# A change to a kernel

A Trainium2 kernel in raw Bass. Each change is traced through the code before it is run; then its result is given, and at the end why.

## The inputs

From the reference program:

~~~python
kernel_name = 'mk_flamingo_gated_d1_seqx_r4_1186a5'
~~~

The reference program's inputs, by name, type and shape:

~~~text
x: float32 [32, 256, 256]
ctx_2048: float32 [32, 77, 512]
g_xattn: float32 [1]
g_ffn: float32 [1]
L0_xattn_Wq: float32 [256, 1024]
L0_xattn_Wkv: float32 [512, 2048]
L0_xattn_null_kv: float32 [2, 64]
L0_xattn_Wout: float32 [1024, 256]
L0_xattn_ln_scale: float32 [256]
L0_xattn_ln_bias: float32 [256]
L0_ffn_Wr: float32 [256, 32]
L0_ffn_br: float32 [32]
L0_ffn_Wg_s: float32 [256, 128]
L0_ffn_bg_s: float32 [128]
L0_ffn_Wu_s: float32 [256, 128]
L0_ffn_bu_s: float32 [128]
L0_ffn_Wd_s: float32 [128, 256]
L0_ffn_bd_s: float32 [256]
L0_ffn_Wg: float32 [32, 256, 128]
L0_ffn_bg: float32 [32, 128]
L0_ffn_Wu: float32 [32, 256, 128]
L0_ffn_bu: float32 [32, 128]
L0_ffn_Wd: float32 [32, 128, 256]
L0_ffn_bd: float32 [32, 256]
~~~

## The kernel

This version passes the check below. Parts that the changes do not touch are left out, as marked.

~~~python
from collections import namedtuple
from contextlib import ExitStack
import concourse.bass as bass
from concourse import mybir
F32 = mybir.dt.float32
F32R = mybir.dt.float32r
I32 = mybir.dt.int32
U32 = mybir.dt.uint32
ACT = mybir.ActivationFunctionType
ALU = mybir.AluOpType
AX = mybir.AxisListType
P = 128
B, N, D = 32, 256, 256
M, CTX = 77, 512
J = M + 1
HEADS, DH = 16, 64
INNER = HEADS * DH
PAIRS = HEADS // 2
HP = PAIRS // 2
TT = N // P
DC, CC = D // P, CTX // P
T = B * N
SCALE = DH ** -0.5
LN_EPS, OUT_EPS = 1e-5, 1e-6
ROUTED, TOPK = 32, 8
I = 128
EW = 2 * DC * I + D
PACKED = EW + 2
LOWEST = -3.0e38
PAGE = 512
# ... lines 31 to 37 stand in the diff
DEPTH = 4
XT = 3
OWNERS = (5, 6)
LATE = (15, 12, 13, 14)
EARLY = DENSE - len(LATE)
SUMMED_FIRST = range(BATCHES * min(LATE), BATCHES * max(LATE))
ONES = slice(3 * ROUTED, 3 * ROUTED + 2)
CG, CBLOCKS = 8, 2
CGROUPS = B // CG
CROWS = CG * M
CBATCHES = CG // CBLOCKS
CCOLS = CROWS // CBLOCKS
CTILES = -(-CROWS // P)
CRING = ["K00", "K01", "C4"] + [f"K0{i}" for i in range(2, PAIRS)] + [f"K1{i}" for i in range(PAIRS)] + [
    "V00", "V01", "V10", "V11", "C0", "V20", "V21", "C1", "V30", "V31", "C2", "V40", "V41", "C3"]
CBANK = 8
PIECE, STAGES = 1024, 4
COLS = PIECE // CC
CTURN = -(-len(CRING) // CBANK) * CBANK
KPART = 2
KSLOTS = 3
VSLOTS = 2
RING = ["X", "N2", "Oa", "T0a", "Ob", "T1a", "L", "Q0", "T1b", "Q1", "PV0a", "PV0b", "T2a", "R", "T3a", "Q2", "T3b", "Q3",
        "PV1a", "PV1b"]
BANK = {"X": 1, "N2": 2, "Oa": 3, "T0a": 0, "Ob": 3, "T1a": 1, "L": 2, "Q0": 0, "T1b": 1, "Q1": 2, "PV0a": 1, "PV0b": 0, "R": 3,
        "T2a": 2, "T3a": 1, "Q2": 0, "T3b": 3, "Q3": 2, "PV1a": 1, "PV1b": 0}
NBANK = 4
EVICTED = [n for n in RING if n[0] not in "OLR"]
# ... lines 66 to 72 stand in the diff
         "over_shift", "cursor", "grown", "slot", "key", "page_end", "top_key", "kept"]
WEIGH = ["divisor", "affinity", "picked", "total", "total_safe", "total_inv", "weight"]
Stores = namedtuple("Stores", "x1 weights scattered x2 x2_ahead shared_split stack_placed")
Kept = namedtuple("Kept", "index weight of_key weighed summed")
Programs = namedtuple("Programs", "sync gpsimd scalar vector tensor")
def runs(name, b):
    if name in ("N2", "L", "R"):
        return 2 <= b <= B + 1
# ... lines 81 to 88 stand in the diff
    eng.matmul(out, left[0], right[0], start=start, stop=False)
    eng.matmul(out, left[1], right[0], start=False, stop=False)
    return eng.matmul(out, left[0], right[1], start=False, stop=stop)
def routed(name, b):
    return (b - 2) * len(ROUTE) + ROUTE.index(name) + 1
def weighted(name, batch):
    return batch * len(WEIGH) + WEIGH.index(name) + 1
def iterations(step):
    for b in range(-2, B + 2):
        step(b, b % 2, b // 2)
def counted(names, semaphore):
    left_out = [0]
    def skip():
        left_out[0] += 1
    def signal(instruction):
        instruction.then_inc(semaphore, 1 + left_out[0])
        left_out[0] = 0
    return skip, signal
def context_phase(nc, ctx, dram, ident, wq, wo, x_rows, norm, opened_by):
    def sb(name, shape, dt=F32):
        return ctx.enter_context(nc.sbuf_tensor(name, shape, dt))
    def sem(name):
        return ctx.enter_context(nc.semaphore(name))
    wkv = [sb(f"wkv_{s}", [P, CC, 2 * INNER], F32R) for s in "hl"]
    stage = [sb(f"stage{i}", [P, PIECE]) for i in range(STAGES - 1)] + [opened_by]
    rows = sb("ctx_rows", [P, CTILES, CTX])
    ctxT = [sb(f"ctxT_{s}", [P, CC, CROWS], F32R) for s in "hl"]
    keys = [[sb(f"keys{i}_{s}", [P, CBATCHES, KPART, 2 * J], F32R) for s in "hl"] for i in range(KSLOTS)]
    null_k = sb("null_k", [P, 1])
# ... lines 118 to 160 left out
    with nc.Block() as block:
        @block.sync
        def _(sp):
# ... lines 164 to 186 left out
            def step(g):
                for name in CRING:
                    if not made_in(name, g):
                        continue
                    if name[0] == "K" and int(name[2]) % KPART == KPART - 1:
                        i, unit = int(name[1]), key_unit(name, g)
                        first = int(name[2]) // KPART * KPART * 2 * J
                        sp.wait_ge(lo, at(CRING, name, g))
                        for out, tile in zip(keys_out, keys[unit % KSLOTS]):
                            sp.dma_start(out[:, g * CG + i * CBATCHES:g * CG + (i + 1) * CBATCHES, first:first + KPART * 2 * J],
# ... lines 197 to 224 left out
        def _(pool):
# ... lines 226 to 234 left out
            for g in range(CGROUPS):
# ... lines 236 to 242 left out
                pool.tensor_tensor(rstd, rstd, minus_half[:, 0:1].broadcast_to([P, CG * TT]), ALU.pow).then_inc(rstd_set, 1)
# ... lines 244 to 247 left out
        def _(act):
# ... lines 249 to 286 left out
            for slot in keys:
                for half, col in halves:
                    last = act.activation(slot[0][half, :, :, col + M], null_k[half, 0:1].unsqueeze(2).broadcast_to([DH, CBATCHES, KPART]), ACT.Copy)
# ... lines 290 to 296 left out
        def _(dve):
# ... lines 298 to 351 left out
            for slot in keys:
                for half, col in halves:
                    dve.tensor_tensor(slot[1][half, :, :, col + M], null_k[half, 0:1].unsqueeze(2).broadcast_to([DH, CBATCHES, KPART]),
# ... lines 355 to 391 left out
                            pe.wait_ge(w_lo, int(name[2]) * P // COLS + 1)
                        col = int(name[2]) * P
                        for c in range(CC):
                            last = split_product(pe, ps[:, 0:CCOLS], [w[:, c, col:col + P] for w in wkv],
                                                 [t[:, c, i * CCOLS:(i + 1) * CCOLS] for t in ctxT], c == 0, c == CC - 1)
                    else:
                        if name == "V00" and g == 0:
                            pe.wait_ge(w_lo, 2 * CC)
                        col = INNER + int(name[2]) * 512
                        for c in range(CC):
                            last = split_product(pe, ps[0:size(i), :], [t[:, c, i * P:i * P + size(i)] for t in ctxT],
                                                 [w[:, c, col:col + 512] for w in wkv], c == 0, c == CC - 1)
                    signal(last)
            pe.wait_ge(made, 2)
            for g in range(-1, CGROUPS):
                step(g)
def weight_views(w):
    return (w[:, 0:DC * I].rearrange("p (c i) -> p c i", c=DC), w[:, DC * I:2 * DC * I].rearrange("p (c i) -> p c i", c=DC),
            w[:, 2 * DC * I:EW])
def attention_phase(nc, ctx, across, dram, stores, ident, wq, wo, opened_by, rows, kept, ahead, norm):
    def sb(name, shape, dt=F32):
        return ctx.enter_context(nc.sbuf_tensor(name, shape, dt))
    def sem(name):
        return across.enter_context(nc.semaphore(name))
# ... lines 416 to 422 stand in the diff
    outT = [sb(f"outT_{s}", [P, PAIRS, N], F32R) for s in "hl"]
    minus_max = [sb(f"minus_max{u}", [P, PAIRS]) for u in range(UNITS)]
    row_sum = [sb(f"row_sum{u}", [P, PAIRS]) for u in range(UNITS)]
    row_inv = [sb(f"row_inv{u}", [P, PAIRS]) for u in range(UNITS)]
    stats = [None, *(sb(f"stats{i}", [P, TT, 6]) for i in (1, 2))]
    mean_var = [None, *(sb(f"mean_var{i}", [P, TT, 2]) for i in (1, 2))]
    minus_half = sb("minus_half", [P, TT])
    eps_col = [None, *(sb(f"eps_col{i}", [P, TT]) for i in (1, 2))]
    minus_mean = sb("minus_mean", [P, TT])
    var_eps = [None, *(sb(f"var_eps{i}", [P, TT]) for i in (1, 2))]
    rstd = [None, *(sb(f"rstd{i}", [P, TT]) for i in (1, 2))]
    shift = sb("shift", [P, TT])
    z = sb("z", [P, TT, D])
    x1 = [sb(f"x1_{i}", [P, TT, D]) for i in range(2)]
    x2T = [sb(f"x2T_{s}", [P, DC, N], F32R) for s in "hl"]
    router = sb("router_raw", [P, DC, ROUTED])
    router_w = sb("router_split", [P, DC, 2, ROUTED], F32R)
    router_bias = sb("router_bias", [P, ROUTED])
    shared = sb("shared", [P, EW])
    bias_rows = sb("bias_rows", [3 * ROUTED, D])
    shared_row = sb("shared_row", [1, D])
    shared_row_split = [sb(f"shared_row_{s}", [1, D], F32R) for s in "hl"]
    before = sb("before", [P, P], F32R)
    every = sb("every", [P, P], F32R)
# ... lines 447 to 469 left out
    over_shift = sb("over_shift", [P, TT, ROUTED])
    slot = sb("slot", [P, TT, ROUTED])
    key = sb("key", [P, TT, ROUTED])
    top_key = sb("top_key", [P, TT, TOPK])
    weight = [sb(f"weight{i}", [P, TT, ROUTED]) for i in range(BUFFERS)]
    kept_index, of_key = kept.index, kept.of_key
    grown = sb("grown", [P, ROUTED])
    x_in = sb("x_in", [P, TT, D])
    xn = sb("xn", [P, TT, D])
    xnT = [sb(f"xnT_{s}", [P, DC, N], F32R) for s in "hl"]
    kT = [sb(f"kT_{s}", [P, PAIRS, 2 * J], F32R) for s in "hl"]
    v_main = [sb(f"v_main{i}", [P, 2, PAIRS, P], F32R) for i in range(2)]
    v_rest = [sb(f"v_rest{i}", [P, 2, 2, HP, P], F32R) for i in range(2)]
    qT = [sb(f"qT_{s}", [P, PAIRS, N], F32R) for s in "hl"]
    exps = [sb(f"exps{i}", [P, PAIRS, J]) for i in range(2)]
    probs = [sb(f"probs{i}", [P, PAIRS * J]) for i in range(2)]
    pT = [sb(f"pT_{s}", [P, HP + 1, N], F32R) for s in "hl"]
    sim = [ctx.enter_context(nc.psum_tensor(f"sim{i}", [P, 2, 512], F32)) for i in range(2)]
    ring = [ctx.enter_context(nc.psum_tensor(f"ring{i}", [P, 512], F32)) for i in range(NBANK)]
    const_loaded, zeroed, made = sem("const_loaded"), sem("zeroed"), sem("made")
    null_loaded, null_hi, null_lo, null_placed = sem("null_v_loaded"), sem("null_v_hi"), sem("null_v_lo"), sem("null_v_placed")
    gate_ready, rows_ready = sem("gate_ready"), sem("rows_ready")
    x_loaded, res_loaded = sem("x_loaded"), sem("res_loaded")
    keys_loaded = sem("keys_loaded")
# ... lines 494 to 501 stand in the diff
    sim_full, max_done, exp_done = sem("sim_full"), sem("max_done"), sem("exp_done")
    inv_done, probs_ready = sem("inv_done"), sem("probs_ready")
    stats_done, aggregated, eps_done, rstd_done = (
        [None, *(sem(f"{n}{i}") for i in (1, 2))] for n in ("stats_done", "aggregated", "eps_done", "rstd_done"))
    negated, shift_done = sem("negated"), sem("shift_done")
    applied = [sem(f"applied{i}") for i in range(3)]
    biased, summed = sem("biased"), sem("summed")
    matched, weight_made = sem("matched"), sem("weight_made")
    x_tiles = dram["x"].rearrange("b (t p) d -> b p t d", p=P)
    x1_tiles = dram["x1"].rearrange("(b t p) d -> b p t d", t=TT, p=P)
    x2_cols = [dram[f"x2T_{s}"].rearrange("c p n -> p c n") for s in "hl"]
    weight_tiles = dram["weights"].rearrange("(b t p) e -> b p t e", t=TT, p=P)
    def main_values(batch, part, pair):
        return v_main[batch % 2][:, part, pair, :]
    def rest_values(batch, part, half, pair):
        return v_rest[batch % 2][0:PAIRS * REST, part, half, pair, :]
    def buffer(batch):
        return rows[batch % BUFFERS]
    def weights_by_key(batch):
        return weight[batch % BUFFERS][:, :, :].unsqueeze(2).broadcast_to([P, TT, TOPK, ROUTED])
    def bank_of(name, b):
        return BANK["R"] if b == B + 1 else BANK[name]
    def bank(name, b):
# ... lines 525 to 532 left out
        if name in ("T1b", "T3b"):
            return ps[0:PAIRS * REST, 0:N], [t[0:PAIRS * REST, HP, :] for t in pT]
        if name[0] == "T":
            tt = int(name[1]) % 2
            return ps[:, :].rearrange("p (h n) -> p h n", h=4), [t[:, 0:HP, tt * P:(tt + 1) * P] for t in pT]
        if name[0] == "Q":
            q = 2 * int(name[1])
            return by_two, [t[:, q:q + 2, :] for t in qT]
        q = HP * int(name[2]) + 2 * "ab".index(name[3])
        return by_two, [t[:, q:q + 2, :] for t in outT]
    def sync(sp, dense):
        def load_keys(batch):
            for part, name in zip(kT, ("keys_h", "keys_l")):
                sp.dma_start(part[:, :, :].rearrange("p q j -> p (q j)").bitcast(F32), dram[name][batch]).then_inc(keys_loaded, 16)
        def load_values(batch):
            of_batch = dram["values"][batch * M:(batch + 1) * M, :]
            by_pair = of_batch.rearrange("m (a s d) -> m a s d", s=2, d=DH)
            by_head = of_batch.rearrange("m (a h d) -> m a h d", h=PAIRS, d=DH)
            main = v_main[batch % 2][:, :, :, :].rearrange("p s q d -> p (s q) d")
            rest = v_rest[batch % 2][:, :, :, :, :].rearrange("p s f q d -> p (s f) q d")
            for s in range(2):
                sp.dma_start(main[s * DH:(s + 1) * DH, :, s * DH:(s + 1) * DH].bitcast(F32),
                             by_pair[0:DH, :, s, :]).then_inc(values_loaded[batch % 2], 16)
            for head in range(PAIRS):
# ... lines 557 to 573 stand in the diff
        sp.dma_start(scale_row[:, :], dram["ln_scale"].unsqueeze(0).broadcast_to([P, D])).then_inc(const_loaded, 16)
        sp.dma_start(bias_row[:, :], dram["ln_bias"].unsqueeze(0).broadcast_to([P, D])).then_inc(const_loaded, 16)
        sp.dma_start(router[:, :, :], dram["Wr"].rearrange("(c p) e -> p c e", p=P)).then_inc(const_loaded, 16)
        sp.dma_start(router_bias[:, :], dram["br"].unsqueeze(0).broadcast_to([P, ROUTED])).then_inc(const_loaded, 16)
        sp.dma_start(gate2[:, 0:1], dram["g_ffn"].unsqueeze(0).broadcast_to([P, 1])).then_inc(const_loaded, 16)
        def load_ahead():
            for dst, name in zip(weight_views(shared), ("Wg_s", "Wu_s", "Wd_s")):
                src = dram[name] if name == "Wd_s" else dram[name].rearrange("(c p) i -> p c i", p=P)
                sp.dma_start(dst, src).then_inc(ahead_loaded, 16)
            for i in range(3):
                sp.dma_start(bias_rows[i * ROUTED:(i + 1) * ROUTED, :], dram["bd"]).then_inc(ahead_loaded, 16)
            sp.dma_start(shared_row[:, :], dram["bd_s"].unsqueeze(0)).then_inc(ahead_loaded, 16)
            with nc.allow_non_contiguous_dma(reason="two columns of 128 elements"):
                for i, name in enumerate(("bg_s", "bu_s")):
                    sp.dma_start(ahead["shared_bias"][:, i:i + 1], dram[name].unsqueeze(1)).then_inc(ahead_loaded, 16)
        def store_weights(batch):
            sp.wait_ge(weight_made, weighted("weight", batch))
            sp.dma_start(weight_tiles[batch], weight[batch % BUFFERS][:, :, :]).then_inc(weights_stored[batch % BUFFERS], 16)
        def place_shared_row():
            sp.wait_ge(shared_row_ready, 1)
            sp.wait_ge(stack_cleared, 1)
            for i, part in enumerate(shared_row_split):
                sp.dma_start(ahead["bias_stack"][3 * ROUTED + i:3 * ROUTED + i + 1, :].bitcast(F32), part[:, :].bitcast(F32)).then_inc(stack_placed, 16)
        def step(b, par, h):
            if b == B - 2:
                load_ahead()
            if b == B - 1:
                sp.wait_ge(ring_full, nth(RING, "Q3", B - 2))
                sp.wait_ge(x2_stored, 32 * (B - 3))
                for i, tile in enumerate(xT_ahead(wq)):
                    for cols, part in zip(x2_cols, tile):
                        sp.dma_start(part[:, :, :].bitcast(F32), cols[:, :, i * PAGE:(i + 1) * PAGE]).then_inc(x2_ahead, 16)
# ... lines 606 to 612 stand in the diff
                elif b >= 1:
                    sp.wait_ge(ring_full, nth(RING, "PV1b", b - 1))
                load_values(b + 1)
            if b == -1:
                sp.wait_ge(null_lo, 1)
                for v in v_rest:
                    rest = v[:, :, :, :, :].rearrange("p s f q d -> p (s f) q d")
# ... lines 620 to 626 stand in the diff
            if 2 <= b <= B + 1:
                sp.wait_ge(ring_lo, nth(EVICTED, "N2", b))
                for cols, part in zip(x2_cols, x2T):
                    sp.dma_start(cols[:, :, (b - 2) * N:(b - 1) * N], part[:, :, :].bitcast(F32)).then_inc(x2_stored, 16)
            if 3 <= b <= B + 1:
                store_weights(b - 3)
            if 0 <= b <= B - 1:
# ... lines 634 to 640 stand in the diff
                place_shared_row()
# ... lines 642 to 648 stand in the diff
                next(dense)
                next(dense)
            if b == B:
                next(dense)
        iterations(step)
        store_weights(B - 1)
        for _ in dense:
            pass
    def gpsimd(pool, dense):
        pool.memset(minus_half[:, :], -0.5).then_inc(made, 1)
        for i, eps in ((1, OUT_EPS), (2, LN_EPS)):
            pool.memset(eps_col[i][:, :], eps).then_inc(made, 1)
        pool.wait_ge(made, 3)
        def prepare():
            for t in (*(v[:, :, :, :].rearrange("p s q d -> p (s q d)") for v in v_main),
# ... lines 664 to 670 stand in the diff
            pool.wait_ge(routing_set, 1)
            pool.affine_select(out=triangle[:, :], in_=triangle[:, :], compare_op=ALU.is_gt, fill=0.0, base=0,
                               pattern=[[1, P]], channel_multiplier=-1).then_inc(routing_set, 1)
            pool.wait_ge(routing_set, 2)
            pool.tensor_copy(before[:, :], triangle[:, :]).then_inc(routing_set, 1)
            pool.memset(every[:, :].bitcast(F32), 1.0).then_inc(routing_set, 1)
            pool.memset(ones[:, :], 1.0).then_inc(routing_set, 1)
            pool.memset(cursor[:, :], 0.0).then_inc(routing_set, 1)
            pool.memset(page_end[:, :], 0.0).then_inc(routing_set, 1)
            pool.memset(page[1][:, :], -1.0).then_inc(routing_set, 1)
        def make_rstd(i, batch):
            pool.wait_ge(aggregated[i], batch + 1)
            pool.tensor_tensor(var_eps[i][:, :], mean_var[i][:, :, 1], eps_col[i][:, :], ALU.add).then_inc(eps_done[i], 1)
            pool.wait_ge(eps_done[i], batch + 1)
            pool.tensor_tensor(rstd[i][:, :], var_eps[i][:, :], minus_half[:, :], ALU.pow).then_inc(rstd_done[i], 1)
            if i == 2:
                pool.tensor_scalar(minus_mean[:, :], mean_var[i][:, :, 0], -1.0, None, ALU.mult).then_inc(negated, 1)
                pool.wait_ge(negated, batch + 1)
                pool.wait_ge(rstd_done[i], batch + 1)
                pool.tensor_tensor(shift[:, :], minus_mean[:, :], rstd[i][:, :], ALU.mult).then_inc(shift_done, 1)
        def scatter(b, picks):
            batch = b - 3
            for k in picks:
                at = batch * TT * TOPK + k
                pool.indirect_dma_start(dram["pages"], bass.IndirectOffsetOnAxis(ap=kept_index[:, at:at + 1].bitcast(U32), axis=0),
                                        buffer(batch)[:, k // TOPK, :], None).then_inc(scattered[batch % BUFFERS], 16)
        def weigh(batch):
            pool.wait_ge(matched, batch + 1)
            pool.wait_ge(weight_made, weighted("weight", batch))
            pool.tensor_tensor(of_key[:, :, :, :], of_key[:, :, :, :], weights_by_key(batch), ALU.mult).then_inc(kept.weighed, 1)
        def step(b, par, h):
# ... lines 702 to 709 stand in the diff
            if 3 <= b <= B:
                weigh(b - 3)
            if 1 <= b <= B:
                pool.wait_ge(res_loaded, 16 * b)
                if b == 1:
                    pool.wait_ge(rows_ready, 2)
                if b >= 3:
                    pool.wait_ge(x1_stored[1 - par], 16 * (h - 1 + par))
                    pool.wait_ge(applied[2], b - 2)
                pool.tensor_tensor(x1[1 - par][:, :, :], x_res[:, :, :], bias_row[:, :].unsqueeze(1).broadcast_to([P, TT, D]),
                                   ALU.add).then_inc(biased, 1)
            if scatters:
# ... lines 722 to 729 stand in the diff
            if b == B:
                next(dense)
                scatter(b, range(4, TT * TOPK))
            if scatters:
                scatter(b, range(8, 12))
            if 1 <= b <= B:
                make_rstd(2, b - 1)
            if b == B:
                pool.wait_ge(route_made, routed("kept", b))
                scatter(b + 1, range(TT * TOPK))
            if b == B + 1:
                pool.wait_ge(route_made, routed("kept", b))
                scatter(b + 1, range(TT * TOPK))
            if b == -2:
                prepare()
            if b == -1:
                prepare_routing()
            if scatters:
                scatter(b, range(12, 16))
        iterations(step)
        for _ in dense:
            pass
    def scalar(act, dense):
        skip, signal = counted(EVICTED, ring_hi)
# ... lines 754 to 758 left out
        def exp(u, b, first=0, end=PAIRS):
            if first == 0:
# ... lines 761 to 763 left out
            for h in range(first, end):
# ... lines 765 to 797 left out
        def step(b, par, h):
            here = 0 <= b <= B - 1
            if b == -2:
                act.wait_ge(null_loaded, 16)
                act.activation(null_rows[:, 0, :, :], null_v[:, :].unsqueeze(1).broadcast_to([1, 2, DH]), ACT.Copy).then_inc(null_hi, 1)
# ... lines 803 to 811 left out
            for name in EVICTED:
# ... lines 813 to 824 left out
                if name == "Q1" and 2 <= b <= B + 1:
                    act.wait_ge(route_made, routed("logits", b))
# ... lines 827 to 842 left out
    def vector(dve, dense):
# ... lines 844 to 854 left out
        def normalise(u, b):
# ... lines 856 to 862 left out
            e, inv = exps[u % 2], row_inv[u][:, :].unsqueeze(2)
            main = probs[u % 2][:, 0:PAIRS * DH].rearrange("p (h j) -> p h j", j=DH)
            rest = probs[u % 2][:, PAIRS * DH:PAIRS * J].rearrange("p (h j) -> p h j", j=REST)
            dve.tensor_tensor(main, e[:, :, 0:DH], inv.broadcast_to([P, PAIRS, DH]), ALU.mult)
            dve.tensor_tensor(rest, e[:, :, DH:J], inv.broadcast_to([P, PAIRS, REST]), ALU.mult).then_inc(probs_ready, 1)
# ... lines 868 to 892 left out
        def each_tile(row):
            return row[:, :].unsqueeze(1).broadcast_to([P, TT, ROUTED])
        def made_by(step, b):
            dve.wait_ge(route_made, routed(step, b))
        def route(gap, b, par, h):
            if gap == "logits":
# ... lines 899 to 902 left out
                dve.tensor_tensor(logits[:, :, :], parts[:, 0], router_bias[:, :].unsqueeze(1).broadcast_to([P, TT, ROUTED]),
                                  ALU.add).then_inc(route_made, 1)
                made_by("biased", b)
                dve.tensor_tensor(logits[:, :, :], parts[:, 1], logits[:, :, :], ALU.add).then_inc(route_made, 1)
            elif gap == "top":
# ... lines 908 to 910 left out
                last.then_inc(route_made, 1)
            elif gap == "mask":
# ... lines 913 to 915 left out
                last.then_inc(route_made, 1)
                made_by("without_top", b)
                dve.tensor_tensor(mask[:, :, :], logits[:, :, :], without_top[:, :, :], ALU.not_equal).then_inc(route_made, 1)
            elif gap == "placed":
                if b == 2:
                    dve.wait_ge(routing_set, 8)
                dve.wait_ge(ring_full, nth(RING, "R", b))
                dve.tensor_tensor(placed_to[:, :, :], bank("R", b)[:, 0:(TT + 1) * ROUTED].rearrange("p (t e) -> p t e", e=ROUTED),
                                  cursor[:, :].unsqueeze(1).broadcast_to([P, TT + 1, ROUTED]), ALU.add).then_inc(route_made, 1)
            elif gap == "opened":
                made_by("placed", b)
                dve.tensor_tensor(opened[:, :], next_end, page_end[:, :], ALU.is_gt).then_inc(route_made, 1)
                dve.tensor_tensor(over[:, :, :], placed, each_tile(page_end), ALU.is_ge).then_inc(route_made, 1)
            elif gap == "page":
                made_by("opened", b)
                dve.tensor_tensor_scan(page[par][:, :], ones[:, :], opened[:, :], page[1 - par][:, ROUTED - 1:ROUTED],
                                       ALU.mult, ALU.add).then_inc(route_made, 1)
            elif gap == "moved":
                made_by("page", b)
                dve.scalar_tensor_tensor(out=moved[:, :], in0=page[par][:, :], scalar=float(PAGE), in1=page_end[:, :],
                                         op0=ALU.mult, op1=ALU.subtract).then_inc(route_made, 1)
                dve.scalar_tensor_tensor(out=opened_by[:, (b - 2) * ROUTED:(b - 1) * ROUTED], in0=page[par][:, :], scalar=1.0,
                                         in1=opened[:, :], op0=ALU.add, op1=ALU.mult).then_inc(route_made, 1)
                made_by("moved", b)
                dve.tensor_tensor(page_shift[:, :], moved[:, :], opened[:, :], ALU.mult).then_inc(route_made, 1)
            elif gap == "slot":
                made_by("page_shift", b)
                dve.tensor_tensor(over_shift[:, :, :], over[:, :, :], each_tile(page_shift), ALU.mult).then_inc(route_made, 1)
                dve.tensor_tensor(cursor[:, :], next_end, page_shift[:, :], ALU.add).then_inc(route_made, 1)
                dve.scalar_tensor_tensor(out=grown[:, :], in0=opened[:, :], scalar=float(PAGE), in1=page_shift[:, :],
                                         op0=ALU.mult, op1=ALU.add).then_inc(route_made, 1)
                made_by("over_shift", b)
                dve.tensor_tensor(slot[:, :, :], placed, over_shift[:, :, :], ALU.add).then_inc(route_made, 1)
            elif gap == "key":
                made_by("slot", b)
                dve.scalar_tensor_tensor(out=key[:, :, :], in0=slot[:, :, :], scalar=1.0, in1=mask[:, :, :].bitcast(F32),
                                         op0=ALU.add, op1=ALU.mult).then_inc(route_made, 1)
                dve.tensor_tensor(page_end[:, :], page_end[:, :], grown[:, :], ALU.add).then_inc(route_made, 1)
# ... lines 954 to 956 left out
                last.then_inc(route_made, 1)
            elif gap == "kept":
                made_by("top_key", b)
                dve.tensor_scalar(kept_index[:, (b - 2) * TT * TOPK:(b - 1) * TT * TOPK].rearrange("p (t k) -> p t k", t=TT),
                                  top_key[:, :, :], -1.0, None, ALU.add).then_inc(route_made, 1)
# ... lines 962 to 976 left out
        def scale_weights(batch):
# ... lines 978 to 980 left out
            dve.scalar_tensor_tensor(out=weight[batch % BUFFERS][:, :, :], in0=picked[:, :, :], scalar=gate2[:, 1:2],
                                     in1=total_inv[:, :].unsqueeze(2).broadcast_to([P, TT, ROUTED]),
# ... lines 983 to 989 left out
        def match(batch):
# ... lines 991 to 993 left out
            dve.tensor_tensor(of_key[:, :, :, :], key[:, :, :].unsqueeze(2).broadcast_to([P, TT, TOPK, ROUTED]),
                              top_key[:, :, :].unsqueeze(3).broadcast_to([P, TT, TOPK, ROUTED]), ALU.is_equal).then_inc(matched, 1)
# ... lines 996 to 1016 left out
        def step(b, par, h):
            here, routes = 0 <= b <= B - 1, 2 <= b <= B + 1
            if b == -1:
                dve.wait_ge(null_hi, 1)
                dve.tensor_tensor(null_rows[:, 1, :, :], null_v[:, :].unsqueeze(1).broadcast_to([1, 2, DH]),
# ... lines 1022 to 1080 left out
    def tensor(pe, dense):
# ... lines 1082 to 1094 left out
        def accumulate(out, products):
            for k, (left, right) in enumerate(products):
                last = split_product(pe, out, left, right, start=k == 0, stop=k == len(products) - 1)
            return last
        def free(name, b):
            i, at = RING.index(name) - 1, b
            while at >= -1:
                if i < 0:
                    i, at = i + len(RING), at - 1
                elif bank_of(RING[i], at) == bank_of(name, b) and runs(RING[i], at):
# ... lines 1105 to 1107 left out
                    elif held == "L":
                        pe.wait_ge(route_made, routed("logits", at))
                    elif held == "R":
                        pe.wait_ge(route_made, routed("placed", at))
# ... lines 1112 to 1116 left out
        def output(name, b, par, h):
# ... lines 1118 to 1127 left out
            elif name in ("T1b", "T3b"):
                first = int(name[1]) - 1
                pe.wait_ge(probs_ready, UNITS * b + first + 2)
# ... lines 1131 to 1174 left out
            elif name == "R":
                if b == 2:
                    pe.wait_ge(routing_set, 8)
                pe.wait_ge(route_made, routed("mask", b))
# ... lines 1179 to 1189 left out
        def step(b, par, h):
# ... lines 1191 to 1194 left out
            for name in RING if b >= -1 else ():
# ... lines 1196 to 1199 left out
                if name == "L" and b == B:
                    next(dense)
                    pe.wait_ge(route_made, routed("logits", b))
# ... lines 1203 to 1212 left out
def xT_ahead(wq):
    return [[w[:, :, i * PAGE:(i + 1) * PAGE] for w in wq] for i in range(INNER // PAGE)]
def expert_phase(nc, ctx, across, dram, stores, ident, opened_by, kept, ahead, wq):
    def sb(name, shape, dt=F32):
        return ctx.enter_context(nc.sbuf_tensor(name, shape, dt))
    def sem(name):
        return across.enter_context(nc.semaphore(name))
    shared_split, bias_stack, shared_bias = ahead["shared_split"], ahead["bias_stack"], ahead["shared_bias"]
    xin = [sb(f"xin{i}", [P, PQ, D]) for i in range(DEPTH)]
# ... lines 1222 to 1230 left out
    owner_row = sb("owner_row", [1, PAGES], I32)
    weights = [sb(f"weights{i}", [P, PQ, P]) for i in range(DEPTH)]
    xT = xT_ahead(wq)
    early = len(xT)
    xT += [[sb(f"xT{i}_{s}", [P, DC, PAGE], F32R) for s in "hl"] for i in range(early, XT)]
    weightT = [sb(f"weightT{i}", [P, PAGE], F32R) for i in range(DEPTH)]
    act_gate = [sb(f"act_gate{i}", [P, PAGE]) for i in range(2)]
    hid = [[sb(f"hid{i}_{s}", [P, PAGE], F32R) for s in "hl"] for i in range(2)]
    y = [sb(f"y{i}", [P, PQ, D]) for i in range(DEPTH)]
    parts = [sb("parts0", [P, TOPK + 1, D]), sb("parts1", [P, TOPK + 1, D]), late_parts, sb("parts3", [P, TOPK + 1, D])]
    gu = [[ctx.enter_context(nc.psum_tensor(f"{n}{i}", [P, PAGE], F32)) for n in ("gate_ps", "up_ps")] for i in range(2)]
    hidden = [pair[1] for pair in gu]
    yps = ctx.enter_context(nc.psum_tensor("yps", [P, PQ, D], F32))
    xps = ctx.enter_context(nc.psum_tensor("xps", [P, DC, PAGE], F32))
    table_set, owner_found, owner_spread, owner_full, owner_ready = (
        sem(n) for n in ("table_set", "owner_found", "owner_spread", "owner_full", "owner_ready"))
# ... lines 1247 to 1255 left out
        sem(n) for n in ("gate_full", "up_full", "silu_done", "hidden_ready", "hid_hi", "hid_lo", "down_full"))
# ... lines 1257 to 1263 left out
    x1_tiles = dram["x1"].rearrange("(n q p) d -> n p q d", q=PQ, p=P)
    weight_tiles = dram["weights"].rearrange("(n q p) e -> n p q e", q=PQ, p=P)
    page_rows = dram["pages"].rearrange("(n p q) f -> n p q f", q=PQ, p=P)
    result_rows = dram["results"].rearrange("(n p q) d -> n p q d", q=PQ, p=P)
    dense_tiles = dram["dense"].rearrange("(n q p) d -> n p q d", q=PQ, p=P)
    dense_rows = dram["dense"].rearrange("(b t p) d -> b t p d", t=TT, p=P)
    out_tiles = dram["out"].rearrange("b (t p) d -> b t p d", t=TT, p=P)
    out_rounds = dram["out"].rearrange("b n d -> (b n) d").rearrange("(n q p) d -> n p q d", q=PQ, p=P)
# ... lines 1272 to 1275 left out
    left = range(B - BATCHES, B)
    def opened_pages(batch):
        return ROUTED - 1 + (batch + 1) * N * TOPK // PAGE
# ... lines 1279 to 1301 left out
    def rounds(step, first=0):
        for n in range(first, ROUNDS):
# ... lines 1304 to 1310 left out
    def x1_rows(turn, s):
        return xin[s][:, :, 0:D] if is_late(turn, s) else parts[s // 2][:, PQ * (s % 2):PQ * (s % 2 + 1), :]
    def sync(sp):
        def load_x2(turn, s):
# ... lines 1315 to 1318 left out
            for cols, part in zip(x2_cols, xT[n % XT]):
                sp.dma_start(part[:, :, :].bitcast(F32), cols[:, :, tokens * PAGE:(tokens + 1) * PAGE]).then_inc(xT_loaded[n % XT], 16)
# ... lines 1321 to 1375 left out
        def step(turn, s, batch=None):
# ... lines 1377 to 1400 left out
            if n == EARLY + OPENED + 1:
                store_out(left[0] - 1, 0)
# ... lines 1403 to 1405 left out
            elif s == 1:
                if batch < left[0]:
                    load_dense(batch, 1)
                if not is_zero(batch) and batch < left[0]:
                    store_out(batch - 1, 0)
            elif s == 3:
                if batch + 1 < left[0]:
# ... lines 1413 to 1423 left out
        for batch in left:
            for t in range(TT):
                load_dense(batch, t)
        store_out(left[0] - 1, 1)
        load_x1((ROUNDS - 1) // DEPTH, (ROUNDS - 1) % DEPTH)
        for t in range(TT):
            store_out(left[0], t)
# ... lines 1431 to 1437 left out
    def gpsimd(pool):
# ... lines 1439 to 1441 left out
        for batch in range(B):
            last_round = EARLY + opened_pages(batch) - 1
            done = dram["results"][0:opened_pages(batch) * PAGE, :]
# ... lines 1445 to 1454 left out
    def scalar(act):
# ... lines 1456 to 1471 left out
        def evict(turn, s):
            m = number(turn, s)
            act.wait_ge(stored[s], 16 * turn)
            for q in range(0, PQ, 2):
# ... lines 1476 to 1504 left out
    def vector(dve):
# ... lines 1506 to 1518 left out
        def spread(n):
            dve.wait_ge(weights_loaded[n % DEPTH], 16 * (n // DEPTH + 1))
            w = weights[n % DEPTH]
            dve.tensor_copy(w[:, :, ROUTED:3 * ROUTED].rearrange("p q (a e) -> p q a e", a=2),
                            w[:, :, 0:ROUTED].unsqueeze(2).broadcast_to([P, PQ, 2, ROUTED])).then_inc(weights_spread, 1)
# ... lines 1524 to 1526 left out
        def evict(turn, s):
# ... lines 1528 to 1532 left out
            for a in range(0, PQ, 2):
# ... lines 1534 to 1553 left out
        def sum_next(batch, s, i):
# ... lines 1555 to 1557 left out
            if s >= 2:
                if batch < left[0]:
# ... lines 1560 to 1562 left out
        def find_owners(i):
# ... lines 1564 to 1566 left out
            dve.scalar_tensor_tensor(out=hit[:, :].rearrange("p (b e) -> p b e", b=B),
                                     in0=opened_by[:, :].rearrange("p (b e) -> p b e", b=B), scalar=page_no[:, i:i + 1],
                                     in1=expert_no[:, :].unsqueeze(1).broadcast_to([P, B, ROUTED]),
# ... lines 1570 to 1572 left out
        def step(turn, s, batch=None):
# ... lines 1574 to 1583 left out
            if n == OWNERS[1] + 2:
                dve.wait_ge(owner_full, 1)
                dve.tensor_copy(owner_row[:, :], xps[0:1, 1, 0:PAGES]).then_inc(owner_ready, 1)
# ... lines 1587 to 1602 left out
            if n == OWNERS[1]:
                dve.wait_ge(owner_found, 2)
                dve.tensor_copy(owner_wide[:, :, :], owner_sum[:, :].unsqueeze(2).broadcast_to([P, 2, P])).then_inc(owner_spread, 1)
# ... lines 1606 to 1613 left out
        for t in range(TT):
            sum_tile(left[0], t)
# ... lines 1616 to 1618 left out
    def tensor(pe):
        def turn_rows(turn, s):
# ... lines 1621 to 1629 left out
            if is_dense(turn, s):
                for q in range(PQ):
# ... lines 1632 to 1634 left out
            for c in range(DC):
                for q in range(PQ):
# ... lines 1637 to 1658 left out
        def down(turn, s):
# ... lines 1660 to 1671 left out
            for q in range(PQ):
# ... lines 1673 to 1679 left out
        def step(turn, s, batch=None):
# ... lines 1681 to 1686 left out
            if number(turn, s) == OWNERS[1] + 1:
                pe.wait_ge(owner_spread, 1)
                pe.transpose(xps[:, 1, 0:P], owner_wide[:, 0, :], ident[:, :])
                pe.transpose(xps[:, 1, P:PAGES], owner_wide[0:PAGES - P, 1, :],
                             ident[0:PAGES - P, 0:PAGES - P]).then_inc(owner_full, 1)
# ... lines 1692 to 1701 left out
        def sb(name, shape, dt=F32):
            return across.enter_context(nc.sbuf_tensor(name, shape, dt))
# ... lines 1704 to 1745 left out
def kernel(**inputs):
# ... lines 1747 to 1750 left out
    arrays, dram = {}, {}
# ... lines 1752 to 1756 left out
    for name, array in arrays.items():
        dram[name[3:]] = nc.dram_tensor(name, array.shape, F32, kind="ExternalInput").ap()
    dram["out"] = nc.dram_tensor("out_dram", (B, N, D), F32, kind="ExternalOutput").ap()
    dram["x1"] = nc.dram_tensor("x1_dram", (T, D), F32, kind="Internal").ap()
    for part in "hl":
        dram[f"keys_{part}"] = nc.dram_tensor(f"keys_{part}_dram", (B, P, PAIRS * 2 * J), F32, kind="Internal").ap()
        dram[f"x2T_{part}"] = nc.dram_tensor(f"x2T_{part}_dram", (DC, P, T), F32, kind="Internal").ap()
    dram["values"] = nc.dram_tensor("values_dram", (B * M, 2 * INNER), F32, kind="Internal").ap()
    dram["weights"] = nc.dram_tensor("weights_dram", (T, ROUTED), F32, kind="Internal").ap()
    dram["pages"] = nc.dram_tensor("pages_dram", (PAGES * PAGE, D), F32, kind="Internal").ap()
    dram["dense"] = nc.dram_tensor("dense_dram", (T, D), F32, kind="Internal").ap()
    dram["results"] = nc.dram_tensor("results_dram", (PAGES * PAGE, D), F32, kind="Internal").ap()
    layer(nc, dram)
    return run_bass_kernel_spmd(nc, [arrays], core_ids=[0]).results[0]["out_dram"]
~~~

## The check

Each version is built for the chip and then run in the instruction-level simulator with its race detector on. The run must end, and the outputs must be finite and agree with the reference within bounds. A version can fail by a data race, a semaphore race, a deadlock, NaN or inf, wrong values, a read of memory that it has not written, or a refusal by the build. The simulator fills memory that was never written with NaN and refuses most reads of bytes that still belong to an earlier tile.

## Change 1, to the kernel above

~~~diff
--- before.py
+++ after.py
@@ -31,7 +31,6 @@
 PQ = PAGE // P
 PAGES = T * TOPK // PAGE + ROUTED
 OPENED = PAGES - 1
-FILLS = PAGES // 4
 DENSE = T // PAGE
 BATCHES = PAGE // N
 ROUNDS = DENSE + OPENED
@@ -66,7 +65,6 @@
 UNITS = 2 * TT
 REST = J - DH
 BUFFERS = 3
-FLIGHT = 4
 ROUTE_AFTER = {"T1a": ["logits", "top", "mask"], "PV0b": ["placed"], "Q3": ["opened", "page", "moved", "slot"],
                "PV1a": ["key"], "PV1b": ["kept"]}
 ROUTE = ["biased", "logits", "top", "without_top", "mask", "placed", "opened", "over", "page", "moved", "owner", "page_shift",
@@ -81,8 +79,6 @@
     if name[0] == "O":
         return 1 <= b <= B
     return 0 <= b < B if name[0] in "TP" else -1 <= b < B - 1
-def fills_by(b):
-    return 0 if b < 0 else min(FILLS, 3 * (b + 1), 9 + 2 * (b - 2), 13 + (b - 4))
 def nth(names, name, b):
     return (b + 1) * len(names) + (names.index(name) + 1)
 def split_product(eng, out, left, right, start=True, stop=True):
@@ -416,7 +412,6 @@
     scale_row = sb("scale_row", [P, D])
     bias_row = sb("bias_row", [P, D])
     gate = sb("gate", [P, 2])
-    blank = sb("blank", [P, PQ, D])
     null_v = sb("null_v", [1, DH])
     null_rows = sb("null_rows", [1, 2, 2, DH], F32R)
     x_res = sb("x_res", [P, TT, D])
@@ -494,8 +489,7 @@
     values_loaded = [sem(f"values_loaded{i}") for i in range(2)]
     x1_stored, weights_stored, scattered, x2_stored = stores.x1, stores.weights, stores.scattered, stores.x2
     x2_ahead, shared_row_ready, stack_placed = stores.x2_ahead, stores.shared_split, stores.stack_placed
-    route_made, routing_set, blank_made = sem("route_made"), sem("routing_set"), sem("blank_made")
-    filled = [sem(f"filled{i}") for i in range(FLIGHT)]
+    route_made, routing_set = sem("route_made"), sem("routing_set")
     ahead_loaded, shared_gated, shared_hi, stack_cleared = sem("ahead_loaded"), sem("shared_gated"), sem("shared_hi"), sem("stack_cleared")
     router_hi, router_lo, exp_logits_done = sem("router_hi"), sem("router_lo"), sem("exp_logits_done")
     ring_full, ring_hi, ring_lo = sem("ring_full"), sem("ring_hi"), sem("ring_lo")
@@ -557,17 +551,6 @@
                 col = head % 2 * DH
                 sp.dma_start(rest[head * REST:(head + 1) * REST - 1, :, head // 2, col:col + DH].bitcast(F32),
                              by_head[DH:M, :, head, :]).then_inc(values_loaded[batch % 2], 16)
-        def fill_pages(b, i):
-            if not 0 <= b <= B - 1:
-                return
-            if b == 0:
-                sp.wait_ge(blank_made, 1)
-            else:
-                sp.wait_ge(filled[i], 16 * b)
-            pages = fills_by(b) - fills_by(b - 1)
-            first = (FLIGHT * fills_by(b - 1) + i * pages) * PAGE
-            sp.dma_start(dram["pages"][first:first + pages * PAGE, :].rearrange("(a p q) f -> p a q f", p=P, q=PQ),
-                         blank[:, :, :].unsqueeze(1).broadcast_to([P, pages, PQ, D])).then_inc(filled[i], 16)
         sp.dma_start(null_v[:, :], dram["null_kv"][1:2, :]).then_inc(null_loaded, 16)
         load_keys(0)
         sp.dma_start(gate[:, 0:1], dram["g_xattn"].unsqueeze(0).broadcast_to([P, 1])).then_inc(const_loaded, 16)
@@ -606,7 +589,6 @@
             if -1 <= b <= B - 3:
                 sp.wait_ge(applied[0], b + 2)
                 sp.dma_start(x_in[:, :, :], x_tiles[b + 2]).then_inc(x_loaded, 16)
-            fill_pages(b, 0)
             if -1 <= b <= B - 2:
                 if b == -1:
                     sp.wait_ge(zeroed, 1)
@@ -620,7 +602,6 @@
                     for head in range(PAIRS):
                         sp.dma_start(rest[(head + 1) * REST - 1:(head + 1) * REST, :, head // 2, head % 2 * DH:(head % 2 + 1) * DH].bitcast(F32),
                                      null_rows[:, :, :, :].rearrange("p s f d -> p (s f) d").bitcast(F32)).then_inc(null_placed, 16)
-            fill_pages(b, 1)
             if 0 <= b <= B - 2:
                 sp.wait_ge(sim_full, UNITS * (b + 1))
                 load_keys(b + 1)
@@ -634,7 +615,6 @@
                 if b > 0:
                     sp.wait_ge(biased, b)
                 sp.dma_start(x_res[:, :, :], x_tiles[b]).then_inc(res_loaded, 16)
-            fill_pages(b, 2)
             if b == B:
                 sp.wait_ge(ring_lo, nth(EVICTED, "PV1b", B - 1))
                 next(dense)
@@ -642,7 +622,6 @@
             if 1 <= b <= B:
                 sp.wait_ge(summed, b)
                 sp.dma_start(x1_tiles[b - 1], x1[1 - par][:, :, :]).then_inc(x1_stored[1 - par], 16)
-            fill_pages(b, 3)
             if b == B:
                 next(dense)
             if b == B + 1:
@@ -664,7 +643,6 @@
                       *(v[:, :, :, :, :].rearrange("p s f q d -> p (s f q d)") for v in v_rest)):
                 last = pool.memset(t.bitcast(F32), 0.0)
             last.then_inc(zeroed, 1)
-            pool.memset(blank[:, :, :], 0.0).then_inc(blank_made, 1)
         def prepare_routing():
             pool.memset(ahead["bias_stack"][:, :].bitcast(F32), 0.0).then_inc(stack_cleared, 1)
             pool.memset(triangle[:, :], 1.0).then_inc(routing_set, 1)
@@ -702,8 +680,6 @@
             scatters = 3 <= b < B
             if scatters:
                 pool.wait_ge(route_made, routed("kept", b - 1))
-                for i in range(FLIGHT):
-                    pool.wait_ge(filled[i], 16 * b)
                 scatter(b, range(0, 5))
             if 0 <= b < B:
                 pool.wait_ge(max_done, UNITS * (b + 1))
@@ -722,8 +698,6 @@
                 scatter(b, range(5, 8))
             if b == B:
                 pool.wait_ge(route_made, routed("kept", b - 1))
-                for i in range(FLIGHT):
-                    pool.wait_ge(filled[i], 16 * b)
                 scatter(b, range(0, 4))
             if 1 <= b <= B:
                 make_rstd(1, b - 1)
~~~

### Trace

1. The diff, hunk by hunk.
 - Hunks 1 to 3 drop `FILLS`, `FLIGHT` and `fills_by`.
 - Hunk 4 drops the SBUF tensor `blank`, `[P, PQ, D]` fp32.
 - Hunk 5 drops the semaphores `blank_made` and `filled[0..3]`.
 - Hunk 6 drops `fill_pages`, a DMA from `blank` to `dram["pages"]`.
 - Hunks 7 to 10 drop its four calls in the sync step.
 - Hunk 11 drops the memset of `blank` on gpsimd.
 - Hunks 12 and 13 drop the waits on `filled[i]` ahead of the scatters, in the `scatters` branch and in the `b == B` branch.

2. Dangling names. In the printed lines, `FILLS` is used only in `fills_by`; `FLIGHT` only in `fill_pages`, in the `filled` list and in the two wait loops; `blank` only in its memset and in the DMA. All of these go. `filled` and `blank_made` are local to `attention_phase`, and every printed increment and wait on them goes together. No wait is left without its increment, so no deadlock arises from this. Space only shrinks: 4 * 256 * 4 = 4096 bytes per partition are returned.

3. What the removed DMA wrote. `PAGES = T * TOPK // PAGE + ROUTED` = 8192 * 8 // 512 + 32 = 160, and `FILLS` was 40.
 - For b = 0, `fills_by(0)` = min(40, 3, 5, 9) = 3. The four calls cover pages 0-2, 3-5, 6-8 and 9-11.
 - For b = 1, min(40, 6, 7, 10) = 6, so pages 12 to 23 follow.
 - For b = 31, min(40, 96, 67, 40) = 40, so the cover ends at page 4 * 40 = 160.
 So before the change every row of `dram["pages"]` got a zero, and the scatters then overwrote some of them.

4. Do the removed waits order something else? They stood before `scatter(b, ...)` and held the indirect DMA back until the fills of the same rows had landed. With the fills gone, there is no second writer for those waits to order. The scatter's other inputs keep their orders: `kept_index` by `pool.wait_ge(route_made, routed("kept", b - 1))`. What `buffer(batch)` waits for stands in lines left out, which the diff does not touch. Distinct entries have distinct slots, by the cursor scheme. No new race comes from the scatter side.

5. Were the `filled` waits pacing the pool queue for some later access? For b = 3, pool now goes straight from `routed("kept", 2)` to `scatter(3, range(0, 5))`. The next waits, `max_done`, then `res_loaded`, `x1_stored[1 - par]` and `applied[2]`, are unchanged and name their own producers. On sync, `fill_pages(0, 0)` waited for `blank_made`, which followed `zeroed` in pool's program. The value loads still have `sp.wait_ge(zeroed, 1)` at b = -1. This side stays ordered.

6. Who writes `dram["pages"]` now? It is declared `kind="Internal"`, so nothing arrives from the host. The only printed writer left is `pool.indirect_dma_start(dram["pages"], ...)`, one per `k` in `range(TT * TOPK)`. Each moves 128 rows, so a batch writes 2 * 8 * 128 = 2048 rows. Over 32 batches that gives 65536 rows.
 The picks, checked: for a middle b the ranges 0-5, 5-8, 8-12 and 12-16 make 16. At b = B they are 0-4 and 4-16, then `scatter(b + 1, range(16))`. At b = B + 1 another 16 go out. All 32 batches are covered.

7. How many rows stay unwritten? The tensor has 160 * 512 = 81920 rows, and at most 65536 are written. That leaves at least 16384 rows with nothing in them. They lie in two places. One is the tail of each expert's last page: `page_shift` starts a new page for an expert whose `next_end` exceeds `page_end`, and only rows up to the cursor are filled. The other is pages that are never opened. Full tails would need every one of the 32 expert counts to be a multiple of 512, which drawn inputs do not give.

8. Does the expert phase read those rows? `ROUNDS = DENSE + OPENED`, with `OPENED = PAGES - 1` = 159, is a fixed count, and `rounds` runs `range(first, ROUNDS)`. So 159 pages of 512 rows are worked, 81408 rows, which is at least 15872 more than were scattered. `page_rows = dram["pages"].rearrange("(n p q) f -> n p q f", q=PQ, p=P)` is a view of whole pages, and `xin` is `[P, PQ, D]`, one whole page. The load itself stands in lines left out, but no printed line carries a runtime row count that could cut a page short. The unwritten rows are therefore among those that the load reads, and the simulator fills such memory with NaN.

9. Would NaN stay confined to padding tokens? Taking the products first: in gate and up, each token is a column of the moving operand, so a NaN column would stay a column. In the down product, each token is an output row. Results of padding rows go to `dram["results"]`, and a gather through `kept.index` names only real slots. On that count alone the padding could be harmless.

10. The tokens must first be turned, however. `xin` has tokens on partitions, while `xT` is `[P, DC, PAGE]` with features on partitions. `xps` is `[P, DC, PAGE]`, and `turn_rows` loops `for c in range(DC): for q in range(PQ):`, one 128x128 turn for each pair; its body is left out, and `ident` is passed to this phase. The Trainium skill's page on the TensorE describes a transpose as a matmul with the data as one operand and identity as the other, `out = in.T @ identity`.
 Under that arithmetic, output (feature m, token n) is the sum over the 128 tokens k of in[k, m] * ident[k, n]. A NaN in one token gives NaN * 0 = NaN in every n, so all 128 tokens of the tile are lost. With row = p * 4 + q inside a page, a half-filled page has padding partitions in all four q tiles. Every real token in such a page would then be NaN.

11. Reach of that fault. About 32 last pages, one per expert, are partial, and each holds real entries. Their NaN results would be stored, gathered by `kept.index` and summed into `out`. A multiply by the weight does not clear a NaN. Had the turn been a pure move, NaN would still pass through `xps`, the split halves, the activation and `y` on the way.

12. Weighing. Waits, names and space close; the fault is the lost initial content of `dram["pages"]`. It is met on every schedule, since the row counts alone leave at least 15872 worked rows unwritten. The root is a read of DRAM that was never written, but such DRAM reads as NaN, so NaN in the expert phase and then in `out` is the forecast form. A refusal at the read is the next likeliest form, and a pass would need a transpose that moves NaN without mixing and no check on intermediate values.

Verdict before the run: it produces NaN or inf (chance of passing: 10 in 100).

### Result

The version produced NaN or inf.

~~~text
NonfiniteError: pages_dram has 6912 nan elements, 5.2734375%
~~~

## Why change 1 failed

Another version passed the same check. Against the failing version (the hunks that bear on the fault; 4 others are left out):

~~~diff
--- before.py
+++ after.py
@@ -79,11 +81,13 @@
     if name[0] == "O":
         return 1 <= b <= B
     return 0 <= b < B if name[0] in "TP" else -1 <= b < B - 1
+def fills_by(b):
+    return 0 if b < 0 else min(FILLS, 3 * (b + 1), 9 + 2 * (b - 2), 13 + (b - 4))
 def nth(names, name, b):
     return (b + 1) * len(names) + (names.index(name) + 1)
 def split_product(eng, out, left, right, start=True, stop=True):
-    eng.matmul(out, left[0], right[0], start=start, stop=False)
-    eng.matmul(out, left[1], right[0], start=False, stop=False)
+    eng.matmul(out, left[1], right[0], start=start, stop=False)
+    eng.matmul(out, left[0], right[0], start=False, stop=False)
     return eng.matmul(out, left[0], right[1], start=False, stop=stop)
 def routed(name, b):
     return (b - 2) * len(ROUTE) + ROUTE.index(name) + 1
@@ -551,6 +557,17 @@
                 col = head % 2 * DH
                 sp.dma_start(rest[head * REST:(head + 1) * REST - 1, :, head // 2, col:col + DH].bitcast(F32),
                              by_head[DH:M, :, head, :]).then_inc(values_loaded[batch % 2], 16)
+        def fill_pages(b, i):
+            if not 0 <= b <= B - 1:
+                return
+            if b == 0:
+                sp.wait_ge(blank_made, 1)
+            else:
+                sp.wait_ge(filled[i], 16 * b)
+            pages = fills_by(b) - fills_by(b - 1)
+            first = (FLIGHT * fills_by(b - 1) + i * pages) * PAGE
+            sp.dma_start(dram["pages"][first:first + pages * PAGE, :].rearrange("(a p q) f -> p a q f", p=P, q=PQ),
+                         blank[:, :, :].unsqueeze(1).broadcast_to([P, pages, PQ, D])).then_inc(filled[i], 16)
         sp.dma_start(null_v[:, :], dram["null_kv"][1:2, :]).then_inc(null_loaded, 16)
         load_keys(0)
         sp.dma_start(gate[:, 0:1], dram["g_xattn"].unsqueeze(0).broadcast_to([P, 1])).then_inc(const_loaded, 16)
@@ -589,6 +606,7 @@
             if -1 <= b <= B - 3:
                 sp.wait_ge(applied[0], b + 2)
                 sp.dma_start(x_in[:, :, :], x_tiles[b + 2]).then_inc(x_loaded, 16)
+            fill_pages(b, 0)
             if -1 <= b <= B - 2:
                 if b == -1:
                     sp.wait_ge(zeroed, 1)
@@ -602,6 +620,7 @@
                     for head in range(PAIRS):
                         sp.dma_start(rest[(head + 1) * REST - 1:(head + 1) * REST, :, head // 2, head % 2 * DH:(head % 2 + 1) * DH].bitcast(F32),
                                      null_rows[:, :, :, :].rearrange("p s f d -> p (s f) d").bitcast(F32)).then_inc(null_placed, 16)
+            fill_pages(b, 1)
             if 0 <= b <= B - 2:
                 sp.wait_ge(sim_full, UNITS * (b + 1))
                 load_keys(b + 1)
@@ -615,6 +634,7 @@
                 if b > 0:
                     sp.wait_ge(biased, b)
                 sp.dma_start(x_res[:, :, :], x_tiles[b]).then_inc(res_loaded, 16)
+            fill_pages(b, 2)
             if b == B:
                 sp.wait_ge(ring_lo, nth(EVICTED, "PV1b", B - 1))
                 next(dense)
@@ -622,6 +642,7 @@
             if 1 <= b <= B:
                 sp.wait_ge(summed, b)
                 sp.dma_start(x1_tiles[b - 1], x1[1 - par][:, :, :]).then_inc(x1_stored[1 - par], 16)
+            fill_pages(b, 3)
             if b == B:
                 next(dense)
             if b == B + 1:
@@ -643,6 +664,7 @@
                       *(v[:, :, :, :, :].rearrange("p s f q d -> p (s f q d)") for v in v_rest)):
                 last = pool.memset(t.bitcast(F32), 0.0)
             last.then_inc(zeroed, 1)
+            pool.memset(blank[:, :, :], 0.0).then_inc(blank_made, 1)
         def prepare_routing():
             pool.memset(ahead["bias_stack"][:, :].bitcast(F32), 0.0).then_inc(stack_cleared, 1)
             pool.memset(triangle[:, :], 1.0).then_inc(routing_set, 1)
@@ -680,6 +702,8 @@
             scatters = 3 <= b < B
             if scatters:
                 pool.wait_ge(route_made, routed("kept", b - 1))
+                for i in range(FLIGHT):
+                    pool.wait_ge(filled[i], 16 * b)
                 scatter(b, range(0, 5))
             if 0 <= b < B:
                 pool.wait_ge(max_done, UNITS * (b + 1))
@@ -698,6 +722,8 @@
                 scatter(b, range(5, 8))
             if b == B:
                 pool.wait_ge(route_made, routed("kept", b - 1))
+                for i in range(FLIGHT):
+                    pool.wait_ge(filled[i], 16 * b)
                 scatter(b, range(0, 4))
             if 1 <= b <= B:
                 make_rstd(1, b - 1)
~~~

The removed `fill_pages` DMA was the only printed writer that gave every row of `dram["pages"]` a value. What remains is `pool.indirect_dma_start(dram["pages"], ...)`, which writes only the routed rows: 32 * 16 * 128 = 65536 of 160 * 512 = 81920.

The message fits one page: 6912 / 0.052734375 = 131072 = 512 * 256 elements, and 6912 / 256 = 27 rows. So likely a load through `page_rows` took a page with 485 scattered rows and 27 never written, a partly filled tail. The load itself is left out and the message names no page.

The rule comes from the check as stated: memory never written holds NaN, and a version can fail by NaN or inf. The message shows that it was applied to `pages_dram` itself.

The repair brings back `fill_pages`, its four calls, `fills_by` and the memset of `blank`. This cures the fault: all 160 pages get zeros. The waits on `filled[i]` keep a fill from landing on a scattered row. The reordered matmuls in `split_product` do not bear on it.

Chip, not run: unclear. If the gather, whose lines are left out, names only real slots as step 9 takes it, finite leftovers could be harmless; whether a NaN left in DRAM would cross into real tokens depends on the transpose.

The trace in hindsight. The forecast was right and by the real cause. Steps 6 to 8 decided it: one remaining writer, at least 15872 worked rows unwritten, fixed `ROUNDS`.

Step 5 is false in "The next waits, `max_done`, then `res_loaded`": at b = 3 `weigh(b - 3)` runs between them, waiting on `matched` and `weight_made`. The conclusion there is unaffected.

Step 12's "then in `out`" was not reached: the report is on `pages_dram`.

Step 8 rested on the left-out load, step 10 on the left-out body of `turn_rows`, and step 7's "drawn inputs do not give" was a guess; 27 rows in one page fit a partial tail. The mixing in steps 10 and 11 stays open.

To carry over. When a change removes a zero fill of a DRAM buffer that a scatter then partly overwrites, count the rows the scatter writes against the rows the fixed-count rounds load.
